# A change to a kernel

A Trainium2 kernel in Tile. Each change is traced through the code before it is run; then its result is given, and at the end why.

## The kernel

This version passes the check below.

~~~python
from contextlib import ExitStack
import concourse.bass as bass
import concourse.tile as tile
from concourse import mybir
from concourse.masks import make_block_diagonal
from concourse._compat import with_exitstack
F32 = mybir.dt.float32
AF = mybir.ActivationFunctionType
ALU = mybir.AluOpType
AX = mybir.AxisListType
PSUM = bass.MemoryType.PSUM
DRAM = bass.MemoryType.DRAM
P = 128
H = W = 28
HW = H * W
NPAD = (H + 2) * W
K = 16
NCH = 2
NRT = 128
NT = NRT // 4
NQ = NT // 4
NLT = NQ * 9 // 4
ROWS = 9 * NCH
GN_EPS = 1e-5
BN_EPS = 1e-5
S_MIN, S_MAX = 1e-26, 1e32
ONE = ROWS
MROW = ONE + 1
SUM = 9
PXT = ((0, 384), (384, 400))
MAXED = (0, 4)
REACH = 5.0
SHIFT = (0.0, 35.0)
def chan(rt, j):
    return rt + NRT * j
def prow(j, s):
    return 9 * j + 3 * (s % 3) + s // 3
def ctile(i, t):
    return (i + t) % 4
def places():
    first = [chan(rt, j) for m in MAXED for rt in range(16 * m, 16 * m + 16) for j in range(NCH)]
    return first + [c for c in range(NCH * NRT) if c not in first]
@with_exitstack
def kernel_body(
    ctx: ExitStack,
    tc: tile.TileContext,
    x: bass.AP,
    wd1: bass.AP,
    cw1: bass.AP,
    ws1: bass.AP,
    cent2: bass.AP,
    cw2: bass.AP,
    wsub2: bass.AP,
    sorting: bass.AP,
    nhalf: bass.AP,
    mones: bass.AP,
    consts: bass.AP,
    vec: bass.AP,
    se_w1: bass.AP,
    se_b1: bass.AP,
    se_w2: bass.AP,
    out: bass.AP,
):
    nc = tc.nc
    B, C, _ = x.shape
    NB = C // P
    RED = se_w1.shape[1]
    const = ctx.enter_context(tc.tile_pool(name="const", bufs=1))
    dram = ctx.enter_context(tc.tile_pool(name="dram", bufs=1, space=DRAM))
    drot = ctx.enter_context(tc.tile_pool(name="drot", bufs=3, space=DRAM))
    small = ctx.enter_context(tc.tile_pool(name="small", bufs=3))
    p_acc = ctx.enter_context(tc.tile_pool(name="p_acc", bufs=1, space=PSUM))
    p_ring = ctx.enter_context(tc.tile_pool(name="p_ring", bufs=1, space=PSUM))
    gmat = const.tile([P, P], F32, name="gmat")
    make_block_diagonal(nc, gmat, 8)
    ctx.enter_context(tc.manual_schedule())
    ring = [p_ring.tile([P, 2, 512], F32, name=f"pair{i}") for i in range(3)]
    turn = [0]
    def pair():
        turn[0] += 1
        return ring[turn[0] % 3]
    def bank():
        return pair()[:, 0]
    def spare():
        return ring[(turn[0] + 1) % 3][:, 1]
    def view(t, off, dims):
        return bass.AP(t.tensor, t.offset + off, [list(d) for d in dims])
    d_pat = [dram.tile([NRT * ROWS, HW], F32, name=f"pat{i}") for i in range(4)]
    nc.scalar.preload_act_table_set("natural_log_exp_and_others")
    xpool = ctx.enter_context(tc.tile_pool(name="xpool", bufs=2))
    xs = {}
    def load_x(b, xb):
        t = xpool.tile([P, NB, HW], F32, tag="xt", name="xt")
        nc.gpsimd.dma_start(t, xb.rearrange("(b p) n -> p b n", p=P))
        xs[b] = t
    load_x(0, x[0])
    pts = [const.tile([P, 4, 400], F32, name=f"pt{i}") for i in range(6)]
    for t in pts:
        nc.sync.dma_start(t[ONE::32], view(consts, 0, [[0, 4], [0, 4], [1, 400]]))
    def load(ap, name):
        t = const.tile(list(ap.shape), F32, name=name)
        nc.sync.dma_start(t, ap)
        return t
    vecs = load(vec, "vecs")
    nhalf_sb = load(nhalf, "nhalf_sb")
    mones_sb = const.tile([P, 2, 32], F32, name="mones_sb")
    nc.sync.dma_start(mones_sb, mones.rearrange("l p m -> p l m"))
    c2_sb = const.tile([P, NB, K * 9], F32, name="c2_sb")
    nc.sync.dma_start(c2_sb, cent2.rearrange("(b p) m -> p b m", p=P))
    hpool = ctx.enter_context(tc.tile_pool(name="hpool", bufs=1))
    sort_sb = hpool.tile([P, NB * HW], F32, tag="y", name="sort_sb")
    n_in = sorting.shape[1]
    nc.sync.dma_start(sort_sb[:, :n_in], sorting)
    ident, ranks = sort_sb[:, :P], sort_sb[:, P + 2 * C : n_in]
    earlier = sort_sb[:, P : P + 2 * C].rearrange("p (b c) -> p b c", b=NB)
    perm = sort_sb[:, n_in : n_in + NB * C].rearrange("p (b c) -> p b c", b=NB)
    wd = [load(wd1, "wd0"), const.tile([P, NT, 32], F32, name="wd1")]
    cw = [load(cw1, "cw0"), load(cw2, "cw1")]
    ws = [const.tile([P, NLT, C], F32, name=f"ws{l}") for l in range(2)]
    nc.gpsimd.memset(wd[1], 0.0)
    w1_sb = const.tile([P, NB, RED], F32, name="w1_sb")
    nc.sync.dma_start(w1_sb, se_w1.rearrange("(b p) r -> p b r", p=P))
    w2_sb = load(se_w2, "w2_sb")
    b1_sb = const.tile([RED, 1], F32, name="b1_sb")
    nc.sync.dma_start(b1_sb, se_b1.rearrange("(p o) -> p o", o=1))
    ims = [const.tile([P, NB, NPAD], F32, name=f"im{l}") for l in range(2)]
    sides = {dx: const.tile([P, NB, NPAD], F32, name=f"side{dx}") for dx in (0, 2)}
    def rows(t):
        return t.rearrange("p b (r w) -> p b r w", w=W)
    for t in ims + list(sides.values()):
        nc.vector.memset(rows(t)[:, :, 0 :: H + 1], 0.0)
    for dx, col in ((0, 0), (2, W - 1)):
        nc.vector.memset(rows(sides[dx])[:, :, 1 : H + 1, col : col + 1], 0.0)
    nc.vector.tensor_scalar_mul(gmat, gmat, 1.0 / 8.0)
    mhalf = const.tile([P, NB], F32, name="mhalf")
    nc.vector.memset(mhalf, -0.5)
    ones_sq = const.tile([P, P], F32, name="ones_sq")
    nc.vector.memset(ones_sq, 1.0)
    for t in ring:
        nc.vector.memset(t[:, :, 400:416], 1.0)
    mxs = [const.tile([P, 4, 32], F32, name=f"mx{i}") for i in range(2)]
    for t in mxs:
        nc.vector.memset(t, 0.0)
    totals = [const.tile([P, 13 * 8], F32, name=f"total{i}") for i in range(2)]
    for t in totals:
        nc.gpsimd.memset(t, 0.0)
    nb2_sb = const.tile([P, NB], F32, name="nb2_sb")
    nc.vector.tensor_scalar_mul(nb2_sb, vecs[:, :, 8], -1.0)
    def rsqrt(dst, src, eps, n):
        t = small.tile([P, n], F32, name="rs_t")
        nc.gpsimd.tensor_scalar(t, src, eps, None, op0=ALU.add)
        nc.gpsimd.tensor_tensor(dst, t, mhalf[:, :n], ALU.pow)
    bn = []
    def bn_setup():
        for l in range(2):
            ga, be, mu, va = (vecs[:, :, 4 * l + i] for i in range(4))
            sc = const.tile([P, NB], F32, name=f"bnsc{l}")
            sh = const.tile([P, NB], F32, name=f"bnsh{l}")
            rsqrt(sc, va, BN_EPS, NB)
            nc.vector.tensor_mul(sc, sc, ga)
            nc.vector.tensor_mul(sh, mu, sc)
            nc.vector.tensor_sub(sh, be, sh)
            bn.append((sc, sh))
    def scratch(n):
        return kpool.tile([P, 13, 64], F32, tag="k", name="scratch").rearrange("p i m -> p (i m)")[:, :n]
    def sort_channels():
        sc, sh = bn[0]
        key = small.tile([P, NB], F32, name="key")
        pos = scratch(NB * K * 9)
        nc.vector.tensor_scalar_max(pos, c2_sb.rearrange("p b m -> p (b m)"), 0.0)
        sums = small.tile([P, NB * K], F32, name="sums")
        nc.vector.tensor_reduce(sums, pos.rearrange("p (m s) -> p m s", s=9), axis=AX.X, op=ALU.add)
        nc.vector.tensor_reduce(key, sums.rearrange("p (b k) -> p b k", k=K), axis=AX.X, op=ALU.max)
        t = small.tile([P, NB], F32, name="key_t")
        nc.vector.tensor_scalar_mul(t, sc, -1.0)
        nc.vector.tensor_max(t, t, sc)
        nc.vector.scalar_tensor_tensor(t, t, REACH, sh, op0=ALU.mult, op1=ALU.add)
        nc.vector.tensor_mul(key, key, t)
        ps = bank()
        for b in range(NB):
            dg = scratch(P)
            nc.vector.tensor_scalar_mul(dg, ident, key[:, b : b + 1])
            nc.tensor.matmul(ps[:, b * P : (b + 1) * P], lhsT=ones_sq, rhs=dg, start=True, stop=True)
        row = tpool.tile([P, 832], F32, tag="z", name="row")[:, :C]
        nc.vector.tensor_copy(row, ps[:, :C])
        own = small.tile([P, NB], F32, name="key_own")
        rank = small.tile([P, NB], F32, name="rank")
        for b in range(NB):
            dg = scratch(P)
            nc.vector.tensor_mul(dg, row[:, b * P : (b + 1) * P], ident)
            nc.vector.tensor_reduce(own[:, b : b + 1], dg, axis=AX.X, op=ALU.add)
            gt = scratch(C)
            eq = scratch(C)
            nc.vector.tensor_scalar(gt, row, own[:, b : b + 1], None, op0=ALU.is_gt)
            nc.vector.tensor_scalar(eq, row, own[:, b : b + 1], None, op0=ALU.is_equal)
            nc.vector.tensor_mul(eq, eq, earlier[:, b])
            nc.vector.tensor_add(gt, gt, eq)
            nc.vector.tensor_reduce(rank[:, b : b + 1], gt, axis=AX.X, op=ALU.add)
            nc.vector.tensor_scalar(perm[:, b], ranks, rank[:, b : b + 1], None, op0=ALU.is_equal)
    def sort_bn():
        both = small.tile([P, NB, 2], F32, name="bn_both")
        for i in range(2):
            nc.vector.tensor_copy(both[:, :, i], bn[0][i])
        ps = bank()
        for v in range(NB):
            for b in range(NB):
                nc.tensor.matmul(
                    ps[:, 2 * v : 2 * v + 2], lhsT=perm[:, b, v * P : (v + 1) * P], rhs=both[:, b],
                    start=(b == 0), stop=(b == NB - 1),
                )
        for i in range(2):
            nc.vector.tensor_copy(bn[0][i], ps[:, i : 2 * NB : 2])
    PART = 384
    parts = {}
    def load_part(ap, i):
        t = tpool.tile([P, 832], F32, tag="z", name="part")[:, : NB * PART].rearrange("p (b m) -> p b m", b=NB)
        nc.sync.dma_start(t, ap[:, i * PART : (i + 1) * PART].rearrange("(b p) m -> p b m", p=P))
        parts[i] = t
    def sort_ws1(i):
        t = parts.pop(i)
        for j in range(PART // P):
            ps = bank()
            for b in range(NB):
                nc.tensor.matmul(
                    ps[:, :C], lhsT=t[:, b, j * P : (j + 1) * P], rhs=perm[:, b], start=(b == 0), stop=(b == NB - 1)
                )
            w = ws[0][:, i * PART // P + j]
            if j == 1:
                nc.vector.tensor_copy(w, ps[:, :C])
            else:
                nc.scalar.copy(w, ps[:, :C])
    d_c2 = [dram.tile([C, K * 9], F32, name=f"dc2{i}") for i in range(2)]
    d_ws2 = dram.tile([C, 9 * C], F32, name="dws2")
    def by_position(ps, rhs, m):
        for v in range(NB):
            for b in range(NB):
                nc.tensor.matmul(
                    ps[:, v, :m], lhsT=perm[:, b, v * P : (v + 1) * P], rhs=rhs[:, b], start=(b == 0), stop=(b == NB - 1)
                )
    def sort_c2():
        ps = pair()
        by_position(ps, c2_sb, K * 9)
        for i in range(2):
            t = scratch(NB * K * 9).rearrange("p (b m) -> p b m", b=NB)
            if i == 0:
                nc.scalar.copy(t, ps[:, :, : K * 9])
            else:
                nc.scalar.copy(
                    t.rearrange("p b (s k) -> p b s k", k=K), ps[:, :, : K * 9].rearrange("p b (k s) -> p b s k", s=9)
                )
            nc.scalar.dma_start(view(d_c2[i], 0, [[K * 9, P], [P * K * 9, NB], [1, K * 9]]), t)
    def sort_ws2(i):
        t = parts.pop(i)
        ps = pair()
        by_position(ps, t, PART)
        r = tpool.tile([P, 832], F32, tag="z", name="part")[:, : NB * PART].rearrange("p (b m) -> p b m", b=NB)
        nc.scalar.copy(r, ps[:, :, :PART])
        nc.scalar.dma_start(view(d_ws2, i * PART, [[9 * C, P], [P * 9 * C, NB], [1, PART]]), r)
    def place_wd2(j, s):
        m = K * 9
        nc.sync.dma_start(
            wd[1][prow(j, s) :: 32, :, K * j : K * j + K],
            view(d_c2[1], NRT * j * m + s * K, [[m, 4], [4 * m, NT], [1, K]]),
        )
    def place_cw2(c, t, j):
        i, m = (c - t) % 4, K * 9
        p = 32 * c + K * j
        nc.sync.dma_start(
            cw[1][p : p + K, t::4, K * j : K * j + 9],
            view(d_c2[0], (NRT * j + 4 * t + i) * m, [[9, K], [16 * m, NQ], [1, 9]]),
        )
    def place_ws2(i, t, j):
        p = 32 * i + 16 * t + 8 * j
        nc.sync.dma_start(
            ws[1][p : p + 8, : 2 * NQ],
            view(d_ws2, (NRT * j + 4 * t + i) * 9 * C, [[C, 8], [8 * 9 * C, 2 * NQ], [1, C]]),
        )
    def place_tail(i, j):
        nc.sync.dma_start(
            ws[1][32 * i + j : 32 * i + 32 : 2, 2 * NQ :],
            view(d_ws2, (NRT * j + i) * 9 * C + 8 * C, [[4 * 9 * C, 16], [64 * 9 * C, NQ // 4], [1, C]]),
        )
    squares = []
    def square_codes(l):
        wf = wd[l].rearrange("p t m -> p (t m)")
        for c0 in range(0, NT * 32, 384):
            n = min(384, NT * 32 - c0)
            sq = tpool.tile([P, 832], F32, tag="z", name="sq")[:, :n]
            nc.gpsimd.tensor_tensor(sq, wf[:, c0 : c0 + n], wf[:, c0 : c0 + n], ALU.mult)
            squares.append((c0, n, sq))
    def setup_codes(l):
        wf = wd[l].rearrange("p t m -> p (t m)")
        for c0, n, sq in squares:
            ps = bank()
            nc.tensor.matmul(ps[:, :n], lhsT=nhalf_sb, rhs=sq, start=True, stop=True)
            nc.vector.tensor_add(wf[:, c0 : c0 + n], wf[:, c0 : c0 + n], ps[:, :n])
        squares.clear()
        nc.vector.tensor_add(wd[l], wd[l], mones_sb[:, l].unsqueeze(1).to_broadcast([P, NT, 32]))
    tpool = ctx.enter_context(tc.tile_pool(name="tpool", bufs=3))
    epool = ctx.enter_context(tc.tile_pool(name="epool", bufs=2))
    npool = ctx.enter_context(tc.tile_pool(name="npool", bufs=2))
    kpool = ctx.enter_context(tc.tile_pool(name="kpool", bufs=3))
    qpool = ctx.enter_context(tc.tile_pool(name="qpool", bufs=3))
    spool = ctx.enter_context(tc.tile_pool(name="spool", bufs=2))
    gst = {}
    nrm = {}
    def gn_stats(b, k):
        if k == 0:
            gst[b] = small.tile([P, NB, 2], F32, name="gn_mv")
        st = small.tile([P, 2, 6], F32, name="gn_st")
        for i in range(2):
            nc.vector.bn_stats(st[:, i, :], xs[b][:, k, i * (HW // 2) : (i + 1) * (HW // 2)])
        nc.vector.bn_aggr(gst[b][:, k, :], st)
    def gn_mean(b):
        mv = gst[b]
        ps = spare()[:, : 2 * NB]
        nc.tensor.matmul(ps, lhsT=gmat, rhs=mv.rearrange("p b t -> p (b t)"), start=True, stop=True)
        gm = small.tile([P, NB, 2], F32, name="gn_gm", bufs=6)
        nc.scalar.copy(gm.rearrange("p b t -> p (b t)"), ps)
        dv = small.tile([P, NB], F32, name="gn_dv")
        nc.gpsimd.tensor_sub(dv, mv[:, :, 0], gm[:, :, 0])
        nc.gpsimd.tensor_mul(dv, dv, dv)
        gst[b] = gm, dv
    def gn_var(b):
        gm, dv = gst.pop(b)
        ps = spare()[:, :NB]
        nc.tensor.matmul(ps, lhsT=gmat, rhs=dv, start=True, stop=True)
        var = small.tile([P, NB], F32, name="gn_var")
        nc.scalar.copy(var, ps)
        nc.gpsimd.tensor_add(var, var, gm[:, :, 1])
        rstd = small.tile([P, NB], F32, name="gn_rstd", bufs=6)
        rsqrt(rstd, var, GN_EPS, NB)
        nb = small.tile([P, NB], F32, name="gn_nb", bufs=6)
        nc.gpsimd.tensor_mul(nb, gm[:, :, 0], rstd)
        nc.gpsimd.tensor_scalar(nb, nb, -1.0, None, op0=ALU.mult)
        nrm[b] = rstd, nb
    def gn_apply(b, k):
        rstd, nb = nrm[b]
        nc.scalar.activation(
            ims[0][:, k, W : W + HW], xs[b][:, k], AF.Identity, bias=nb[:, k : k + 1], scale=rstd[:, k : k + 1]
        )
        if k == NB - 1:
            xs.pop(b)
    def shift(l, dx, k):
        img, to = rows(ims[l])[:, k, 1 : H + 1], rows(sides[dx])[:, k, 1 : H + 1]
        if dx == 0:
            nc.scalar.copy(to[:, :, 1:W], img[:, :, 0 : W - 1])
        else:
            nc.scalar.copy(to[:, :, 0 : W - 1], img[:, :, 1:W])
    STEPS = [(dx, k, h) for dx in (1, 0, 2) for k in range(NB) for h in range(2)]
    def to_pat(l, i, pat, px=0, n=HW):
        dx, k, h = STEPS[i]
        p0, m = P // 2 * h, P // 2
        v = (ims[l] if dx == 1 else sides[dx])[p0 : p0 + m, k, px:]
        nc.gpsimd.dma_start(
            view(pat, (ROWS * p0 + 9 * k + 3 * dx) * HW + px, [[ROWS * HW, m], [HW, 3], [1, n]]),
            bass.AP(v.tensor, v.offset, [list(v.ap[0]), [W, 3], [1, n]]),
        )
    ys = {}
    se = {}
    def se_hidden(b):
        _, ysum = ys[b]
        ps = spare()[:, :1]
        n = 0
        for k in range(NB):
            for i in range(2):
                nc.tensor.matmul(
                    ps[0:RED], lhsT=w1_sb[:, k, :], rhs=ysum[:, k, i : i + 1],
                    start=(n == 0), stop=(n == 2 * NB - 1),
                )
                n += 1
        hid = small.tile([RED, 1], F32, name="se_hid")
        nc.scalar.activation(hid, ps[0:RED], AF.Relu, bias=b1_sb, scale=1.0 / HW)
        se[b] = hid
    def se_gate(b):
        hid = se.pop(b)
        ps = spare()[:, :NB]
        for k in range(NB):
            nc.tensor.matmul(
                ps[:, k : k + 1], lhsT=w2_sb[:, k * P : (k + 1) * P], rhs=hid, start=True, stop=True
            )
        gt = small.tile([P, NB], F32, name="se_gt")
        for k in range(NB):
            nc.scalar.activation(
                gt[:, k : k + 1], ps[:, k : k + 1], AF.Exp, bias=nb2_sb[:, k : k + 1], scale=-1.0
            )
        se[b] = gt
    def se_scale(b):
        gt = se[b]
        nc.vector.tensor_scalar_add(gt, gt, 1.0)
        nc.vector.reciprocal(gt, gt)
        se[b] = gt
    def half(k, i):
        return slice(None), k, slice(i * (HW // 2), (i + 1) * (HW // 2))
    def gate(b, k, i):
        gt, nb = se[b], nrm[b][1]
        y = ys[b][0][half(k, i)]
        nc.scalar.activation(y, y, AF.Identity, bias=nb[:, k : k + 1], scale=gt[:, k : k + 1])
    def finish(b, k, i):
        y, xt = ys[b][0][half(k, i)], xs[b][half(k, i)]
        rstd, _ = nrm[b]
        nc.vector.scalar_tensor_tensor(y, xt, rstd[:, k : k + 1], y, op0=ALU.mult, op1=ALU.add)
    def relu(b, k, i):
        y = ys[b][0][half(k, i)]
        nc.scalar.activation(y, y, AF.Relu)
    def residual(b, k, i):
        y = ys[b][0][half(k, i)]
        nc.gpsimd.tensor_add(y, y, xs[b][half(k, i)])
    def store(b, ob):
        nc.gpsimd.dma_start(ob.rearrange("(b p) n -> p b n", p=P), ys.pop(b)[0])
        for d in (se, nrm, xs):
            d.pop(b)
    maxed = [0]
    def patches(u, tile):
        px, n = u["px"]
        pt = pts[tile]
        if u["maxed"]:
            u["mx"] = mxs[maxed[0] % 2]
            maxed[0] += 1
        for i in range(4):
            nc.sync.dma_start(
                pt[32 * i : 32 * i + ROWS, :, :n],
                view(u["pat"], (16 * u["m"] + i) * ROWS * HW + px, [[HW, ROWS], [4 * ROWS * HW, 4], [1, n]]),
            )
        u["pt"] = pt
    def logits(u, rows):
        l, n = u["l"], u["px"][1]
        ps = [pair(), pair()]
        for t in range(4):
            for i in range(4):
                c = 32 * ctile(i, t)
                nc.tensor.matmul(
                    ps[t // 2][c : c + 32, t % 2, :n],
                    lhsT=wd[l][32 * i : 32 * i + rows, 4 * u["m"] + t, :],
                    rhs=u["pt"][32 * i : 32 * i + rows, t, :n],
                    start=True, stop=True,
                )
        return ps
    def blocks(u):
        return (u["px"][1] + 31) // 32
    def a_logits(u):
        u["lg"] = logits(u, ONE + 1)
    def a_turn(u):
        nb = blocks(u)
        u["z"] = []
        for ps in u.pop("lg"):
            z = tpool.tile([P, 832], F32, tag="z", name="z")
            nc.vector.transpose(z[:, : 64 * nb].rearrange("p (t m) -> p t m", t=2), ps[:, :, : 32 * nb])
            u["z"].append(z)
    def a_max(u, v):
        nb = blocks(u)
        nc.vector.tensor_reduce(
            u["mx"][:, 2 * v : 2 * v + 2].rearrange("p t (j b) -> p t b j", j=2)[:, :, :nb],
            u["z"].pop(0)[:, : 64 * nb].rearrange("p (t b j k) -> p t b j k", t=2, j=2, k=K),
            axis=AX.X, op=ALU.max,
        )
    def m_turn(u):
        mt = small.tile([P, 4, 32], F32, name="mt")
        nc.vector.transpose(mt.rearrange("p a b -> p (a b)"), u["mx"].rearrange("p a b -> p (a b)"))
        u["mt"] = mt
    def m_out(u):
        d = drot.tile([4 * 256, 32], F32, tag="dm", name="dm")
        for p0, n in ((0, P), (P, 96)):
            nc.sync.dma_start(view(d, 32 * p0, [[32, n], [256 * 32, 4], [1, 32]]), u["mt"][:n])
        u["dm"] = d
    def m_in(u):
        n = u["px"][1]
        for j in range(NCH):
            nc.sync.dma_start(
                u["pt"][MROW + j :: 32, :, :n],
                view(u["dm"], j * 512, [[1024, 4], [256 * 32 + 1024, 4], [1, n]]),
            )
    def b_logits(u):
        u["lg"] = logits(u, MROW + NCH if u["maxed"] else ONE + 1)
    def b_exp(u):
        n = u["px"][1]
        u["e"] = []
        for ps in u.pop("lg"):
            e = epool.tile([P, 2, 400], F32, tag="e", name="e")
            nc.scalar.activation(e[:, :, :n], ps[:, :, :n], AF.Exp, scale=2.0)
            u["e"].append(e)
    def b_num(u):
        l, n = u["l"], u["px"][1]
        es = u.pop("e")
        u["nm"] = [pair(), pair()]
        for t in range(4):
            for i in range(4):
                c = 32 * ctile(i, t)
                nc.tensor.matmul(
                    u["nm"][t // 2][32 * i : 32 * i + 32, t % 2, :n],
                    lhsT=cw[l][c : c + 32, 4 * u["m"] + t, :],
                    rhs=es[t // 2][c : c + 32, t % 2, :n],
                    start=True, stop=True,
                )
    def b_turn(u):
        nb = blocks(u)
        nt = npool.tile([P, 13, 4, 32], F32, tag="nt", name="nt")
        for v, ps in enumerate(u.pop("nm")):
            nc.vector.transpose(
                nt[:, :nb, 2 * v : 2 * v + 2].rearrange("p b t r -> p t b r"),
                ps[:, :, : 32 * nb].rearrange("p t (b r) -> p t b r", r=32),
            )
        rc = small.tile([P, 104], F32, name="rc")
        u["nt"] = nt[:, :nb].rearrange("p b t (j r) -> p (b t j) r", j=2)
        nc.vector.reciprocal(rc[:, : 8 * nb], u["nt"][:, :, SUM])
        u["rc"] = rc[:, : 8 * nb]
    tails = {}
    def c_scale(u):
        nb, m = blocks(u), u["m"]
        key = u["key"], m // 4
        nt, rc = u.pop("nt"), u.pop("rc")
        q = kpool.tile([P, 13, 64], F32, tag="k", name="k")
        nc.gpsimd.tensor_tensor(
            q[:, :nb].rearrange("p b (a s) -> p (b a) s", s=8), nt[:, :, :8],
            rc.unsqueeze(2).to_broadcast([P, 8 * nb, 8]), ALU.mult,
        )
        if m % 4 == 0:
            tails[key] = spool.tile([P, 13, 32], F32, tag="tail", name="tail")
        nc.gpsimd.tensor_tensor(
            tails[key][:, :nb, 8 * (m % 4) : 8 * (m % 4) + 8],
            nt[:, :, 8].rearrange("p (b a) -> p b a", a=8), rc.rearrange("p (b a) -> p b a", a=8), ALU.mult,
        )
        if not u["maxed"]:
            for t, v in zip(totals, (nt[:, :, SUM], rc)):
                nc.gpsimd.tensor_add(t[:, : 8 * nb], t[:, : 8 * nb], v)
        u["k"] = q
    def c_turn(u):
        nb, m = blocks(u), u["m"]
        q = qpool.tile([P, 2, 416], F32, tag="q", name="q")
        nc.vector.transpose(
            q[:, :, : 32 * nb].rearrange("p h (b r) -> p h b r", r=32),
            u.pop("k")[:, :nb].rearrange("p b (h r) -> p h b r", h=2),
        )
        u["q"] = [q[:, 0], q[:, 1]]
        if m % 4 == 3:
            q = spool.tile([P, 416], F32, tag="qt", name="qt")
            nc.vector.transpose(q[:, : 32 * nb], tails.pop((u["key"], m // 4))[:, :nb].rearrange("p b r -> p (b r)"))
            u["q"].append(q)
    accs = {}
    def c_look(u, o, h):
        l, m, n = u["l"], u["m"], u["px"][1]
        key = u["key"], o
        first, last = (m, h) == (0, 0), (m, h) == (NQ - 1, 2)
        if first:
            accs[key] = p_acc.tile([P, 512], F32, tag=f"acc{o}", name=f"acc{o}")
        nc.tensor.matmul(
            accs[key][:, :n], lhsT=ws[l][:, 2 * m + h if h < 2 else 2 * NQ + m // 4, o * P : (o + 1) * P],
            rhs=u["q"][h][:, :n], start=first, stop=last,
        )
        if last:
            evacuate(u, o, accs.pop(key))
    def evacuate(u, o, acc):
        l, b, pi = u["l"], u["b"], u["pi"]
        px, n = u["px"]
        sc, sh = bn[l]
        if l == 0:
            nc.scalar.activation(
                ims[1][:, o, W + px : W + px + n], acc[:, :n], AF.Relu,
                bias=sh[:, o : o + 1], scale=sc[:, o : o + 1],
            )
        else:
            if b not in ys:
                y = hpool.tile([P, NB, HW], F32, tag="y", name="y")
                ysum = small.tile([P, NB, 2], F32, name="ysum")
                ys[b] = y, ysum
            y, ysum = ys[b]
            nc.scalar.activation(
                y[:, o, px : px + n], acc[:, :n], AF.Identity,
                bias=sh[:, o : o + 1], scale=sc[:, o : o + 1], accum_out=ysum[:, o, pi : pi + 1],
            )
    LC = 3
    LOOKS = [(m, o, h) for m in range(NQ) for o in range(2) for h in range(3 if m % 4 == 3 else 2)]
    LOGITS, LOAD, MOVE, EXP, LOOK_A, NUM, TURN, SMALL, LOOK_B, MAX, LOOK_C, TURN_BACK, REST = range(13)
    class Plan:
        def __init__(self, step, lead, lb):
            self.step = step
            self.lead = lead
            self.lb = lb
            self.ns = len(PXT) * NQ * step
            self.end = self.ns + LC * step
            self.jobs = {}
            self.tiles = []
            self.loads = []
        def at(self, slot, pos, f, *a):
            self.jobs.setdefault((slot, pos), []).append((f, a))
        def emit(self):
            free = [-99] * len(pts)
            for slot, last, u in sorted(self.loads, key=lambda v: v[:2]):
                tile = free.index(min(free))
                assert free[tile] <= slot
                free[tile] = last
                self.at(slot, LOAD, patches, u, tile)
            for n0, of in self.tiles:
                slots = [n0 + (LC + q) * self.step for q in range(NQ)]
                more = [2 if (s, MAX) in self.jobs else 0 for s in slots]
                k, room = 0, len(LOOKS) - sum(more)
                for q, s in enumerate(slots):
                    n = (q + 1) * room // NQ - q * room // NQ + more[q]
                    for i, (m, o, h) in enumerate(LOOKS[k : k + n]):
                        self.at(s, LOOK_A if i < n // 2 + n % 2 - more[q] // 2 else LOOK_B if i < n - more[q] else LOOK_C, c_look, of[m], o, h)
                    k += n
            for key in sorted(self.jobs):
                for f, a in self.jobs[key]:
                    f(*a)
        def stage(self, l, b, pat, s0, maxed):
            at = self.at
            for pi, px in enumerate(PXT):
                n0 = s0 + pi * NQ * self.step
                of = []
                for m in range(NQ):
                    s = n0 + m * self.step
                    u = {"l": l, "b": b, "pi": pi, "px": px, "pat": pat, "key": (l, b, pi), "m": m, "maxed": m in maxed}
                    of.append(u)
                    if m in maxed:
                        a = s - self.lb
                        self.loads.append((a - self.lead, s, u))
                        at(a, MAX, a_logits, u)
                        at(a, MAX, a_turn, u)
                        at(a + 1, TURN_BACK, a_max, u, 0)
                        at(a + 2, TURN_BACK, a_max, u, 1)
                        at(a + 2, TURN_BACK, m_turn, u)
                        at(a + 3, MOVE, m_out, u)
                        at(a + 4, MOVE, m_in, u)
                    else:
                        self.loads.append((s - self.lead, s, u))
                    at(s, LOGITS, b_logits, u)
                    at(s, EXP, b_exp, u)
                    at(s, NUM, b_num, u)
                    at(s, TURN, b_turn, u)
                    at(s, TURN, c_scale, u)
                    at(s + 1, TURN_BACK, c_turn, u)
                self.tiles.append((n0, of))
        def prep(self, l, pat, t):
            for i, dx in enumerate((0, 2)):
                for k in range(NB):
                    self.at(t + 4 * i + 2 + k, REST, shift, l, dx, k)
            for i in range(len(STEPS)):
                self.at(t + i, REST, to_pat, l, i, pat)
        def prep_near(self, l, pat, t, slots, t2, slots2):
            for i, dx in enumerate((0, 2)):
                for k in range(NB):
                    self.at(t + i, REST, shift, l, dx, k)
            for i in range(len(STEPS)):
                self.at(t + i * slots // len(STEPS), REST, to_pat, l, i, pat, *PXT[0])
                self.at(t2 + i * slots2 // len(STEPS), REST, to_pat, l, i, pat, *PXT[1])
        def norm(self, b, t):
            self.at(t, REST, gn_stats, b, 0)
            self.at(t + 1, REST, gn_stats, b, 1)
            self.at(t + 2, SMALL, gn_mean, b)
            self.at(t + 3, SMALL, gn_var, b)
            self.at(t + 4, REST, gn_apply, b, 0)
            self.at(t + 5, REST, gn_apply, b, 1)
        def close(self, b, ob, te, pace):
            self.at(te, SMALL, se_hidden, b)
            self.at(te + 1, SMALL, se_gate, b)
            self.at(te + 1, REST, se_scale, b)
            for n, (k, i) in enumerate((k, i) for k in range(NB) for i in range(2)):
                self.at(te + 2 + n // 2, REST, gate, b, k, i)
                self.at(te + 3 + n // pace, REST, finish, b, k, i)
                self.at(te + 4 + n // pace, REST, relu, b, k, i)
                self.at(te + 5 + n // pace, REST, residual, b, k, i)
            self.at(te + 5 + 3 // pace, REST, store, b, ob)
    NS = len(PXT) * NQ
    stages = [(0, 0)]
    for b in range(B):
        if b + 1 < B:
            stages.append((0, b + 1))
        stages.append((1, b))
    def pat_of(l, b):
        return d_pat[2 * l + b % 2]
    for k in range(NB):
        gn_stats(0, k)
    gn_mean(0)
    gn_var(0)
    for k in range(NB):
        gn_apply(0, k)
    for i, (dx, k, h) in enumerate(STEPS):
        if dx != 1 and h == 0:
            shift(0, dx, k)
        to_pat(0, i, d_pat[0], *PXT[0])
    square_codes(0)
    setup_codes(0)
    bn_setup()
    sort_channels()
    sort_bn()
    plan = Plan(1, 3, 6)
    for si, (l, b) in enumerate(stages):
        t = si * NS
        plan.stage(l, b, pat_of(l, b), t, () if l == 0 else MAXED)
        if l == 0 and b >= 1:
            n0 = -3 if b == 1 else t - 2 * NS - 3
            plan.at(n0 - 2, REST, load_x, b, x[b])
            plan.norm(b, n0)
            plan.prep(0, pat_of(0, b), {1: 1, 2: 32, 3: 56}.get(b, t - 2 * NS + 3))
        if l == 1:
            if b in (0, B - 1):
                t0 = t - NS + LC
                plan.prep_near(1, pat_of(1, b), t0, 4, t0 + 4, 8)
            else:
                plan.prep(1, pat_of(1, b), 44 if b == 1 else t - 2 * NS + LC + 1)
            plan.at(t + NS, REST, load_x, b, x[b])
            plan.close(b, out[b], t + NS + LC, 1 if b < B - 2 else 2)
    for i in range(len(STEPS)):
        plan.at(i // 3, REST, to_pat, 0, i, d_pat[0], *PXT[1])
    n1 = NLT * P // PART
    for i in range(n1):
        if i < 2:
            plan.at(-6, REST, load_part, ws1, i)
            plan.at(-1, REST, sort_ws1, i)
        else:
            plan.at((i - 2) * 3 // 4 - 1, REST, load_part, ws1, i)
            plan.at((i - 2) * 3 // 4, (LOOK_A, LOOK_B)[i % 2], sort_ws1, i)
    plan.at(3, REST, sort_c2)
    for i in range(9 * C // PART):
        plan.at(3 + i, REST, load_part, wsub2, i)
        plan.at(4 + i, REST, sort_ws2, i)
    moves = [(place_wd2, j, s) for j in range(NCH) for s in range(9)]
    moves += [(place_cw2, i, t, j) for j in range(NCH) for i in range(4) for t in range(4)]
    moves += [(place_ws2, i, t, j) for j in range(NCH) for i in range(4) for t in range(2)]
    moves += [(place_tail, i, j) for j in range(NCH) for i in range(4)]
    for i, (f, *a) in enumerate(moves):
        plan.at(6 + i // 3, REST, f, *a)
    plan.at(14, REST, square_codes, 1)
    plan.at(15, REST, setup_codes, 1)
    plan.emit()
    good = small.tile([P, 2], F32, name="good")
    for i, lim in enumerate((S_MAX, 1.0 / S_MIN)):
        t = small.tile([P, 1], F32, name="ext")
        nc.vector.tensor_reduce(t, totals[i], axis=AX.X, op=ALU.max)
        nc.vector.tensor_scalar(good[:, i : i + 1], t, lim, None, op0=ALU.is_le)
    ps = bank()
    nc.tensor.matmul(ps[0:1, 0:2], lhsT=ones_sq[:, 0:1], rhs=good, start=True, stop=True)
    count = small.tile([1, 1], F32, name="count")
    nc.vector.tensor_reduce(count, ps[0:1, 0:2], axis=AX.X, op=ALU.add)
    bad = small.tile([1, 1], mybir.dt.int32, name="bad")
    nc.vector.tensor_scalar(bad, count, -1.0, 2.0 * P, op0=ALU.mult, op1=ALU.add)
    flag = nc.values_load(bad[0:1, 0:1])
    with tc.If(flag > 0):
        with tc.For_i(0, B) as bi:
            load_x("g", x[bass.ds(bi, 1)].rearrange("o c n -> (o c) n"))
            plan = Plan(8, 3, 6)
            plan.norm("g", 0)
            plan.prep(0, d_pat[0], 8)
            s0 = 32
            plan.stage(0, "g", d_pat[0], s0, range(NQ))
            plan.prep(1, d_pat[2], s0 + plan.end)
            s1 = s0 + plan.end + 24
            plan.stage(1, "g", d_pat[2], s1, range(NQ))
            plan.at(s1 + plan.end - 4, REST, load_x, "g", x[bass.ds(bi, 1)].rearrange("o c n -> (o c) n"))
            plan.close("g", out[bass.ds(bi, 1)].rearrange("o c n -> (o c) n"), s1 + plan.end, 1)
            plan.emit()
_NAMES = ("L0_conv_centroids1", "L0_conv_centroids2"), ("L0_conv_wsub1", "L0_conv_wsub2")
def _lay_out(inputs):
    import numpy as np
    f = lambda n: np.asarray(inputs[n], dtype=np.float32)
    x = f("x")
    bsz, ch = x.shape[:2]
    arrays = {"in_x": x.reshape(bsz, ch, -1)}
    for l in range(2):
        cent, wsub = f(_NAMES[0][l]), f(_NAMES[1][l])
        wd = np.zeros((P, NT, 32), np.float32)
        cw = np.zeros((P, NT, 32), np.float32)
        ws = np.zeros((P, NLT, ch), np.float32)
        for rt in range(NRT):
            t, i = divmod(rt, 4)
            m, t4 = divmod(t, 4)
            for j in range(NCH):
                c, p = chan(rt, j), 32 * ctile(i, t) + K * j
                cw[p : p + K, t, K * j + SUM] = 1.0
                if l == 1:
                    continue
                for s in range(9):
                    wd[32 * i + prow(j, s), t, K * j : K * j + K] = cent[c, :, s]
                    cw[p : p + K, t, K * j + s] = cent[c, :, s]
                    if s < 8:
                        ws[32 * i + 16 * (t4 % 2) + 8 * j + s, 2 * m + t4 // 2] = wsub[c, s]
                    else:
                        ws[32 * i + 8 * (m % 4) + 2 * t4 + j, 2 * NQ + m // 4] = wsub[c, s]
        if l == 1:
            arrays["in_cent2"], arrays["in_cw2"], arrays["in_wsub2"] = cent.reshape(ch, -1), cw, wsub.reshape(ch, -1)
            continue
        arrays["in_wd1"], arrays["in_cw1"], arrays["in_ws1"] = wd, cw, ws.transpose(2, 1, 0).reshape(ch, -1)
    c = np.arange(ch)
    ranks = np.zeros(ch, np.float32)
    ranks[places()] = c
    earlier = (c[None, :] < c[:, None]).astype(np.float32)
    arrays["in_sorting"] = np.concatenate([np.eye(P, dtype=np.float32), earlier[:P], earlier[P:], np.tile(ranks, (P, 1))], 1)
    nhalf = np.zeros((P, P), np.float32)
    mones = np.zeros((2, P, 32), np.float32)
    for i in range(4):
        nhalf[32 * i : 32 * i + 32, 32 * i + ONE] = -0.5
        for j in range(NCH):
            mones[:, 32 * i + MROW + j, K * j : K * j + K] = -1.0
        for l in range(2):
            mones[l, 32 * i + ONE] = -SHIFT[l] / 2
    arrays["in_nhalf"], arrays["in_mones"] = nhalf, mones
    arrays["in_consts"] = np.ones((1, HW), np.float32)
    names = [f"L0_conv_bn{l}_{v}" for l in "12" for v in ("gamma", "beta", "mean", "var")] + ["L0_conv_se_b2"]
    arrays["in_vec"] = np.stack([f(n).reshape(-1, P).T for n in names], axis=2)
    for n in ("se_w1", "se_b1", "se_w2"):
        arrays["in_" + n] = f("L0_conv_" + n)
    return {n: np.ascontiguousarray(a) for n, a in arrays.items()}, x.shape
def kernel(**inputs):
    import concourse.bacc as _bacc
    import concourse.tile as _tile
    from concourse import mybir as _mybir
    from concourse.bass_utils import run_bass_kernel_spmd as _run
    nc = _bacc.Bacc("TRN2", target_bir_lowering=False, num_devices=1)
    arrays, shape = _lay_out(inputs)
    args = [nc.dram_tensor(n, a.shape, _mybir.dt.from_np(a.dtype), kind="ExternalInput").ap() for n, a in arrays.items()]
    flat = arrays["in_x"].shape
    args.append(nc.dram_tensor("out_0_dram", flat, _mybir.dt.float32, kind="ExternalOutput").ap())
    with _tile.TileContext(nc) as tc:
        kernel_body(tc, *args)
    r = _run(nc, [arrays], core_ids=[0])
    return r.results[0]["out_0_dram"].reshape(shape)
~~~

## The check

Each version is built for the chip and then run in the instruction-level simulator with its race detector on. The run must end, and the outputs must be finite and agree with the reference within bounds. A version can fail by a data race, a semaphore race, a deadlock, NaN or inf, wrong values, a read of memory that it has not written, or a refusal by the build. The simulator fills memory that was never written with NaN and refuses most reads of bytes that still belong to an earlier tile. Tile gives a tile its slot at its first write; tiles of one tag take their slots in the order in which the code first writes them, while other ready work may be reordered; a deadlock over slots is found when the kernel is built.

## Change 1, to the kernel above

~~~diff
--- before.py
+++ after.py
@@ -297,7 +297,7 @@
         squares.clear()
         nc.vector.tensor_add(wd[l], wd[l], mones_sb[:, l].unsqueeze(1).to_broadcast([P, NT, 32]))
     tpool = ctx.enter_context(tc.tile_pool(name="tpool", bufs=3))
-    epool = ctx.enter_context(tc.tile_pool(name="epool", bufs=2))
+    epool = ctx.enter_context(tc.tile_pool(name="epool", bufs=4))
     npool = ctx.enter_context(tc.tile_pool(name="npool", bufs=2))
     kpool = ctx.enter_context(tc.tile_pool(name="kpool", bufs=3))
     qpool = ctx.enter_context(tc.tile_pool(name="qpool", bufs=3))
@@ -568,7 +568,7 @@
                 y[:, o, px : px + n], acc[:, :n], AF.Identity,
                 bias=sh[:, o : o + 1], scale=sc[:, o : o + 1], accum_out=ysum[:, o, pi : pi + 1],
             )
-    LC = 3
+    LC = 4
     LOOKS = [(m, o, h) for m in range(NQ) for o in range(2) for h in range(3 if m % 4 == 3 else 2)]
     LOGITS, LOAD, MOVE, EXP, LOOK_A, NUM, TURN, SMALL, LOOK_B, MAX, LOOK_C, TURN_BACK, REST = range(13)
     class Plan:
@@ -577,7 +577,8 @@
             self.lead = lead
             self.lb = lb
             self.ns = len(PXT) * NQ * step
-            self.end = self.ns + LC * step
+            self.lc = LC if step == 1 else 3
+            self.end = self.ns + self.lc * step
             self.jobs = {}
             self.tiles = []
             self.loads = []
@@ -591,7 +592,7 @@
                 free[tile] = last
                 self.at(slot, LOAD, patches, u, tile)
             for n0, of in self.tiles:
-                slots = [n0 + (LC + q) * self.step for q in range(NQ)]
+                slots = [n0 + (self.lc + q) * self.step for q in range(NQ)]
                 more = [2 if (s, MAX) in self.jobs else 0 for s in slots]
                 k, room = 0, len(LOOKS) - sum(more)
                 for q, s in enumerate(slots):
@@ -625,10 +626,10 @@
                         self.loads.append((s - self.lead, s, u))
                     at(s, LOGITS, b_logits, u)
                     at(s, EXP, b_exp, u)
-                    at(s, NUM, b_num, u)
-                    at(s, TURN, b_turn, u)
-                    at(s, TURN, c_scale, u)
-                    at(s + 1, TURN_BACK, c_turn, u)
+                    at(s + 1, NUM, b_num, u)
+                    at(s + 1, TURN, b_turn, u)
+                    at(s + 1, TURN, c_scale, u)
+                    at(s + 2, TURN_BACK, c_turn, u)
                 self.tiles.append((n0, of))
         def prep(self, l, pat, t):
             for i, dx in enumerate((0, 2)):
@@ -695,7 +696,7 @@
         if l == 1:
             if b in (0, B - 1):
                 t0 = t - NS + LC
-                plan.prep_near(1, pat_of(1, b), t0, 4, t0 + 4, 8)
+                plan.prep_near(1, pat_of(1, b), t0, 3, t0 + 3, 8)
             else:
                 plan.prep(1, pat_of(1, b), 44 if b == 1 else t - 2 * NS + LC + 1)
             plan.at(t + NS, REST, load_x, b, x[b])
~~~

### Trace

**Step 1. The diff, in order.**
- `epool` bufs 2 to 4: tag `e`, [P, 2, 400] F32, 3200 B per slot.
- `LC` 3 to 4: start of the look slots, `close` times, `prep`/`prep_near` times.
- `self.lc = LC if step == 1 else 3`: the fallback plan keeps 3; `self.end` uses it.
- `slots` in `emit` uses `self.lc`: decides which looks land where (`acc0`, `acc1`, tags `q`, `qt`).
- `b_num`, `b_turn`, `c_scale` move to s+1, `c_turn` to s+2: ring pairs, tags `e`, `nt`, `rc`, `k`, `tail`, `q`.
- `prep_near` arguments 4/+4 become 3/+3: writes of `d_pat[2]`, `d_pat[3]`.

**Step 2. Space.** Growth is 6400 B, so the total is formed in bytes per partition, padded to 32, with NB=2, C=256, NT=32, NQ=8, NLT=18 and RED taken as 16.
- `const`: gmat 512, pts 38400, vecs 96, nhalf 512, mones 256, c2 1152, wd 8192, cw 8192, ws 36864, w1 128, w2 1024, b1 32, ims 13440, sides 13440, mhalf 32, ones 512, mxs 1024, totals 832, nb2 32, bn 128. Sum 124800.
- Others: xpool 12544, hpool 6272, tpool 9984, epool 12800, npool 13312, kpool 9984, qpool 9984, spool 6656. Sum 81536.
- `small`: `mt` 1536, `rc` 1248, `sums` 384, `gn_st` 192, three six-slot tags 576, sixteen tags at 96 = 1536. Sum 5472.

The total is 211808. The Trainium skill's SBUF page gives 224 KiB less 16 KiB of DMA scratch, that is 212992. About 1,200 B remain. RED = 32 would add 128 B and still fit. Hidden builder constants are not printed; a few words would fit. PSUM is unchanged: 6 ring banks and 2 accumulators, 8 of 8.

**Step 3. Do the `e` slots suffice?** Slot s emits EXP(s) at position 3, then NUM for unit s-1 at position 5. At EXP(s) the two tiles of s-1 are live and two more are wanted: four. The tiles of s-2 had their last reader in slot s-1. Four slots are exactly enough, with no wait on a later reader.

**Step 4. Ring pairs.** Could a pair be taken while its contents are still wanted? `b_logits` takes two at LOGITS and `b_exp` drains them at EXP of the same slot. `sort_ws1` at LOOK_A or LOOK_B takes three in turn and drains each before the next. `b_num` takes two, and `b_turn` drains them at once in TURN. `a_logits` and `a_turn` sit together at MAX. Nothing in the ring lives across these points, so `spare()` at SMALL and `bank()` at REST hit drained pairs. The 1.0 columns 400:416 are written by no new access.

**Step 5. `nt`, `rc`, `k`, `tail`.** `b_turn` and `c_scale` stay adjacent. `k` lives from TURN at s+1 to TURN_BACK at s+2, as long as before. `tail` for units 0 to 3 lives n0+1 to n0+5. The next is first written at n0+5 TURN, giving two live for two slots; the third comes at n0+9.

**Step 6. Looks against `q`.** `q` of unit m is written at n0+m+2 TURN_BACK; look slots are n0+4+q. A look of unit m needs q >= m-1. Its slot in `qpool` (3) is reused at n0+m+5, so its looks must be out by q = m+1. Unit boundaries in LOOKS are 4, 8, 12, 18, 22, 26, 30, 36.

MAX jobs fall at n0-6 and n0-2 of each layer-1 tile, so `more` moves from q=3,7 to q=2,6.
- None: cumulative 4, 9, 13, 18, 22, 27, 31, 36.
- q=6 only: 4, 8, 12, 17, 21, 25, 31, 36.
- q=2 only: 4, 8, 14, 19, 23, 27, 31, 36.
- Both: 4, 8, 14, 18, 22, 26, 32, 36.

The earliest is 14 at q=2: two looks of unit 3 in slot n0+6, after its `c_turn` at n0+5. 32 at q=6 uses unit 7 at n0+10, after n0+9. The latest is 17 at q=3, and unit 3 finishes at q=4. Both bounds hold. `qt` of unit 3 is written at n0+5 and reused at n0+13.

**Step 7. Weights before looks.** Layer-0 parts (6) are sorted by slot 2, and looks start at 4. `moves` has 74 entries and ends at slot 30; `cw[1]` is first read at 33, `ws[1]` at 36 or later.

**Step 8. `ims[1]` to `d_pat`, b=0.** Layer 0 tiles at n0=0 and 8 finish looks at slot 19. `t0` = 32-16+4 = 20: shifts at 20, 21. First-part `to_pat` is at 20 + i*3//12, so 20 to 22; dx=0 starts at 21, dx=2 at 22, each after its shift. The first patch load of stage (1,0) is 32-6-3 = 23, at LOAD. With the former 4 slots it would have run to 23 REST; the new 3 keeps it ahead. The second part spans 23 to 30; the next tile loads at 34-3 = 31. Image 1 overwrites `ims[1]` from look index 32, slot 27, while the direct dx=1 reads end at 25. `sides` are next shifted at 34.

**Step 9. Other images.** The value of B is not printed; B=4 is worked. b=1: producers end at 35, prep at 44 to 55. The m=0 load at 55 needs only channels with h=0, whose last `to_pat` is i=10 at 54. b=2: looks end at 67, prep 69 to 80, next overwrite 91, loads from 87. b=3: looks end at 99, t0=100, first part to 102, load at 103; second part to 110, load at 111.

**Step 10. `y`, one slot.** Tightest is the last pair: b=2 has te = 96+16+4 = 116 and stores at 122 REST. b=3 first evacuates at look index 32, with cumulative 31 at q=6, so slot 123. The store is emitted first, so no slot cycle. `ysum` is complete at t+19 before `se_hidden` at t+20. The `xt` tile of b=2 is released at 122, before the load at 128.

**Step 11. Fallback, step 8.** lc=3 puts looks at n0+24+8q; `c_turn` is at s+2, far earlier. NUM at s+1 precedes the next unit's MAX at s+2. The last look is s0+144, before s0+152 where `prep` begins.

**Step 12. Weighing.** No ordering fault was found. The riskiest new access is `e` held across a slot, closed by `bufs=4`; next is `to_pat` before the load at 23, closed by `t0, 3, t0 + 3, 8`. The remaining risk is the build's space limit, with about 1.2 KB to spare by this sum. The forecast is a pass.

Verdict before the run: it passes the check (chance of passing: 85 in 100).

### Result

The version passed the check. It also gave the right result on a Trainium2 chip.

## Why change 1 passed

A near version deadlocked:

~~~text
DeadlockException: Deadlock detected!
Tile q_33763 (needed by I-33764, InstStreamTranspose from kernel.py::530) is waiting for a slot of tag 'q' (without tag= or offset=, a tile's tag is its name) of pool 'qpool' (bufs=3); all of that tag's slots are held by q_33526, q_33605, q_33684.
If the tiles on a line above must be live at the same time, raise bufs= for their tag or give some of them another tag.
  line 813, in kernel: with _tile.TileContext(nc) as tc:
~~~

From that version to this one:

~~~diff
--- before.py
+++ after.py
@@ -578,5 +578,6 @@
             self.lb = lb
             self.ns = len(PXT) * NQ * step
-            self.end = self.ns + LC * step
+            self.lc = LC if step == 1 else 3
+            self.end = self.ns + self.lc * step
             self.jobs = {}
             self.tiles = []
@@ -592,5 +593,5 @@
                 self.at(slot, LOAD, patches, u, tile)
             for n0, of in self.tiles:
-                slots = [n0 + (LC + q) * self.step for q in range(NQ)]
+                slots = [n0 + (self.lc + q) * self.step for q in range(NQ)]
                 more = [2 if (s, MAX) in self.jobs else 0 for s in slots]
                 k, room = 0, len(LOOKS) - sum(more)
@@ -696,5 +697,5 @@
             if b in (0, B - 1):
                 t0 = t - NS + LC
-                plan.prep_near(1, pat_of(1, b), t0, 4, t0 + 4, 8)
+                plan.prep_near(1, pat_of(1, b), t0, 3, t0 + 3, 8)
             else:
                 plan.prep(1, pat_of(1, b), 44 if b == 1 else t - 2 * NS + LC + 1)
~~~

The easiest place to break was the fallback `Plan(8, 3, 6)`. `c_turn` for unit m runs at n0+8m+2, and `qpool` has `bufs=3`. The `q` tiles of units 0, 1 and 2 are written at n0+2, n0+10 and n0+18; unit 3 wants a slot at n0+26. Unit 0 must have finished its four looks by then.

The passing version has `self.lc = LC if step == 1 else 3` and `slots = [n0 + (self.lc + q) * self.step ...]`. The first look slot is then n0+24, and it emits exactly 4 looks, which is all of unit 0. Later units keep the bound too: cumulative looks are 4, 9, 13, 18, 22, 27, 31, 36 against unit ends 4, 8, 12, 18, 22, 26, 30, 36.

The near version used `LC`, 4, for both plans. Its first fallback look slot was n0+32, after the request at n0+26, so the fourth `q` waited on readers written behind it. The message shows just this: `q_33763`, written by a transpose, waits while three `q` tiles fill `qpool`. It does not name the plan, but the step-1 look slots are the same in both versions, so the fallback is the likely place. The deciding rule is that `tc.manual_schedule()` makes every engine issue its instructions in the order written, while a slot stays held until the last reader of its tile; the message confirms the full tag.

The trace in hindsight. The forecast was right, but the trace closed the real risk only in part. Step 6 states the needed bound, that a unit's looks must be out before its `qpool` slot is reused, and applies it correctly to the step-1 plan. Step 11 never applied it to step 8: "`c_turn` is at s+2, far earlier" settles only write before read. The missing count is unit 0's looks at n0+24 against unit 3's write at n0+26. Step 12 names `e` as the riskiest access, where the near run points to `q`. The build settles the space doubt of step 2, which rested on a guess of RED = 16. Step 9 worked B = 4 by assumption.

To carry over. When a pipeline delay is counted in slots and multiplied by a plan's step, recheck for every step that the tile which reuses a pool slot is first written after the last look at the old one is emitted. Test this bound as well as write before read.
